# A change to a kernel

A Trainium2 kernel in Tile for eight cores. Each change is traced through the code before it is run; then its result is given, and at the end why.

## The reference

~~~python
import numpy as np
import jax
import jax.numpy as jnp
def _softmax(x, axis=-1):
    return jax.nn.softmax(x, axis=axis)
def _gelu(x):
    return jax.nn.gelu(x, approximate=True)
def _silu(x):
    return jax.nn.silu(x)
def _sigmoid(x):
    return jax.nn.sigmoid(x)
def _layernorm(x, axis=-1, eps=1e-5):
    m = jnp.mean(x, axis=axis, keepdims=True)
    v = jnp.var(x, axis=axis, keepdims=True)
    return (x - m) / jnp.sqrt(v + eps)
def _scatter_add(tgt, idx, src, axis=0):
    return tgt.at[idx].add(src)
def _segment_sum(src, seg, n):
    return jax.ops.segment_sum(src, seg, n)
kernel_name = 'mk_conv_seq_d1_conv_nhwc512_0f6552'
def setup_float32(seed: int = 0):
    np.random.seed(seed)
    _w = jnp.asarray
    def _rec_inputs():
        import jax
        import jax.numpy as jnp
        _gk = jax.random.key(0)
        x = -0.0001748 + 1 * jax.random.normal(jax.random.fold_in(_gk, 1), (16, 30, 30, 512), jnp.float32)
        return x
    x = _rec_inputs()
    def _L0_conv_setup():
        import jax, jax.numpy as jnp
        import numpy as np
        D_MODEL = 512
        NUM_HEADS = 8
        BIAS_SIZE = 2 * 30 - 1
        LN_EPS = 1e-05
        def _spatial_bias_matrix(spatial_bias, H, W):
            idx = jnp.arange(H * W)
            hh, ww = (idx // W, idx % W)
            dist = jnp.abs(hh[:, None] - hh[None, :]) + jnp.abs(ww[:, None] - ww[None, :])
            return spatial_bias[:, 0][dist]
        key = jax.random.key(0)
        ks = jax.random.split(key, 12)
        d = D_MODEL
        s = 1.0 / np.sqrt(d)
        inp = {'x': jax.random.normal(ks[0], (16, 30, 30, d), dtype=jnp.float32), 'wq': jax.random.normal(ks[1], (d, d), dtype=jnp.float32) * s, 'bq': jnp.zeros((d,), jnp.float32), 'wk': jax.random.normal(ks[2], (d, d), dtype=jnp.float32) * s, 'bk': jnp.zeros((d,), jnp.float32), 'wv': jax.random.normal(ks[3], (d, d), dtype=jnp.float32) * s, 'bv': jnp.zeros((d,), jnp.float32), 'wo': jax.random.normal(ks[4], (d, d), dtype=jnp.float32) * s, 'bo': jnp.zeros((d,), jnp.float32), 'ln_gamma': jnp.ones((d,), jnp.float32), 'ln_beta': jnp.zeros((d,), jnp.float32), 'spatial_bias': jax.random.normal(ks[5], (BIAS_SIZE, BIAS_SIZE), dtype=jnp.float32) * 0.02}
        return inp
    _L0_conv_all = _L0_conv_setup()
    _L0_conv_in = {k: v for k, v in _L0_conv_all.items() if k in ('wq', 'bq', 'wk', 'bk', 'wv', 'bv', 'wo', 'bo', 'ln_gamma', 'ln_beta', 'spatial_bias', )}
    del _L0_conv_all
    return {
        "x": x,
        "L0_conv_wq": _L0_conv_in["wq"],
        "L0_conv_bq": _L0_conv_in["bq"],
        "L0_conv_wk": _L0_conv_in["wk"],
        "L0_conv_bk": _L0_conv_in["bk"],
        "L0_conv_wv": _L0_conv_in["wv"],
        "L0_conv_bv": _L0_conv_in["bv"],
        "L0_conv_wo": _L0_conv_in["wo"],
        "L0_conv_bo": _L0_conv_in["bo"],
        "L0_conv_ln_gamma": _L0_conv_in["ln_gamma"],
        "L0_conv_ln_beta": _L0_conv_in["ln_beta"],
        "L0_conv_spatial_bias": _L0_conv_in["spatial_bias"],
    }
def reference_float32(x, L0_conv_wq, L0_conv_bq, L0_conv_wk, L0_conv_bk, L0_conv_wv, L0_conv_bv, L0_conv_wo, L0_conv_bo, L0_conv_ln_gamma, L0_conv_ln_beta, L0_conv_spatial_bias):
    import jax
    import jax.numpy as jnp
    def _L0_conv_ref(x, wq, bq, wk, bk, wv, bv, wo, bo, ln_gamma, ln_beta, spatial_bias):
        import jax, jax.numpy as jnp
        import numpy as np
        D_MODEL = 512
        NUM_HEADS = 8
        BIAS_SIZE = 2 * 30 - 1
        LN_EPS = 1e-05
        def _spatial_bias_matrix(spatial_bias, H, W):
            idx = jnp.arange(H * W)
            hh, ww = (idx // W, idx % W)
            dist = jnp.abs(hh[:, None] - hh[None, :]) + jnp.abs(ww[:, None] - ww[None, :])
            return spatial_bias[:, 0][dist]
        B, H, W, d_model = x.shape
        S = H * W
        d_k = d_model // NUM_HEADS
        x_seq = x.reshape(B, S, d_model)
        def proj(w, b):
            return (x_seq @ w + b).reshape(B, S, NUM_HEADS, d_k).transpose(0, 2, 1, 3)
        q = proj(wq, bq)
        k = proj(wk, bk)
        v = proj(wv, bv)
        scores = jnp.einsum('bhqd,bhkd->bhqk', q, k) / jnp.sqrt(jnp.float32(d_k))
        scores = scores + _spatial_bias_matrix(spatial_bias, H, W)[None, None]
        attn = jax.nn.softmax(scores, axis=-1)
        ctx = jnp.einsum('bhqk,bhkd->bhqd', attn, v)
        ctx = ctx.transpose(0, 2, 1, 3).reshape(B, S, d_model)
        out = ctx @ wo + bo
        resid = out + x_seq
        mu = jnp.mean(resid, axis=-1, keepdims=True)
        var = jnp.mean((resid - mu) ** 2, axis=-1, keepdims=True)
        out = (resid - mu) * jax.lax.rsqrt(var + LN_EPS) * ln_gamma + ln_beta
        return out.reshape(B, H, W, d_model)
    def _gn(v, G=32, eps=1e-5):
        B_, H_, W_, C_ = v.shape
        g = v.reshape(B_, H_, W_, G, C_ // G)
        m = jnp.mean(g, axis=(1, 2, 4), keepdims=True)
        s = jnp.var(g, axis=(1, 2, 4), keepdims=True)
        return ((g - m) / jnp.sqrt(s + eps)).reshape(v.shape)
    def _ln_c(v, eps=1e-6):
        m = jnp.mean(v, axis=-1, keepdims=True)
        s = jnp.var(v, axis=-1, keepdims=True)
        return (v - m) / jnp.sqrt(s + eps)
    def _ln_t(v, eps=1e-5):
        m = jnp.mean(v, axis=-1, keepdims=True)
        s = jnp.var(v, axis=-1, keepdims=True)
        return (v - m) / jnp.sqrt(s + eps)
    def _to_tokens(v):
        B_, H_, W_, C_ = v.shape
        return v.reshape(B_, H_ * W_, C_)
    def _from_tokens(t, like):
        return t.reshape(like.shape)
    x = _L0_conv_ref(x, L0_conv_wq, L0_conv_bq, L0_conv_wk, L0_conv_bk, L0_conv_wv, L0_conv_bv, L0_conv_wo, L0_conv_bo, L0_conv_ln_gamma, L0_conv_ln_beta, L0_conv_spatial_bias)
    return x
_drawn_inputs = setup_float32
def setup_float32(seed=0):
    import zlib
    import numpy as np
    out = dict(_drawn_inputs(seed))
    spreads = {'L0_conv_bq': (0.0, 0.8),
     'L0_conv_bk': (0.0, 2.0),
     'L0_conv_bv': (0.0, 0.1),
     'L0_conv_bo': (0.0, 0.1),
     'L0_conv_ln_gamma': (1.0, 0.2),
     'L0_conv_ln_beta': (0.0, 0.1)}
    factors = {'L0_conv_spatial_bias': 39.002}
    for name, (base, spread) in spreads.items():
        noise = np.random.default_rng([zlib.crc32(name.encode()), seed]).standard_normal(out[name].shape)
        drawn = base * np.exp(spread * noise) if base else spread * noise
        out[name] = jnp.asarray(drawn.astype(out[name].dtype))
    for name, factor in factors.items():
        out[name] = (out[name] * factor).astype(out[name].dtype)
    return out
def setup_inputs():
    return {k: jnp.asarray(v).astype(jnp.bfloat16) for k, v in setup_float32(0).items()}
def reference(**inputs):
    out = reference_float32(**{k: v.astype(jnp.float32) for k, v in inputs.items()})
    return jax.tree.map(lambda v: v.astype(jnp.bfloat16), out)
~~~

## The kernel

This version passes the check below.

~~~python
import numpy as np
import concourse.bass as bass
import concourse.masks as masks
from concourse import mybir
from concourse.libnrt import ArmIdentity, get_dma_mask_from_physical
ACT = mybir.ActivationFunctionType
OP = mybir.AluOpType
BF = mybir.dt.bfloat16
F32 = mybir.dt.float32
EPS = 1e-5
NTOK, D, NKT, G = 900, 512, 7, 30
CN = 450
QT = [(0, 128), (128, 128), (256, 128), (384, 66)]
def input_shard_spec():
    return {"x": (("core_a", "core_b", "hbm"), None, None, None)}
def _rank_table():
    arms = [ArmIdentity(k, n=128) for k in range(128)]
    return {a.logical: a for a in arms}
def kernel(tc, ins, outs):
    nc = tc.nc
    x = ins["x"][:].rearrange("b h w d -> (b h w) d")
    out = outs[0][:].rearrange("b h w d -> (b h w) d")
    W = {n: ins[f"L0_conv_w{n}"] for n in "qkvo"}
    B = {n: ins[f"L0_conv_b{n}"] for n in "qkvo"}
    sbias = ins["L0_conv_spatial_bias"]
    by_rank = _rank_table()
    PE, DVE, ACTE, POOL, SP = nc.tensor, nc.vector, nc.scalar, nc.gpsimd, nc.sync
    import contextlib
    with contextlib.ExitStack() as es:
        cst = es.enter_context(tc.tile_pool(name="cst", bufs=1))
        ppool = es.enter_context(tc.tile_pool(name="pp", bufs=24))
        wk2 = es.enter_context(tc.tile_pool(name="wk2", bufs=2))
        wk3 = es.enter_context(tc.tile_pool(name="wk3", bufs=3))
        ps_sc = es.enter_context(tc.tile_pool(name="ps_sc", bufs=2, space=bass.MemoryType.PSUM))
        ps_av = es.enter_context(tc.tile_pool(name="ps_av", bufs=2, space=bass.MemoryType.PSUM))
        ps_m = es.enter_context(tc.tile_pool(name="ps_m", bufs=2, space=bass.MemoryType.PSUM))
        dr = es.enter_context(tc.tile_pool(name="dr", bufs=1, space=bass.MemoryType.DRAM))
        land = dr.tile([8, 2 * NTOK, D], BF, name="land", addr_space="Local")
        HT = dr.tile([G, 59 * G], BF, name="HT", addr_space="Local")
        xn = [cst.tile([128, 8, D], BF, name=f"xn{b}") for b in range(2)]
        wt = {n: cst.tile([128, 4, D], BF, name=f"w{n}") for n in "qkvo"}
        z = cst.tile([G, G], BF, name="z")
        ACTE.dma_start(out=z[:], in_=bass.AP(sbias, 0, [[59, G], [59, G]]))
        def load_x(b, eng):
            for c in range(2):
                for qt, (q0, p) in enumerate(QT):
                    r0 = b * NTOK + c * CN + q0
                    eng.dma_start(out=xn[b][:p, c * 4 + qt, :], in_=x[r0:r0 + p, :])
        load_x(0, SP)
        for n in "qkv":
            ACTE.dma_start(out=wt[n][:], in_=W[n][:, :].rearrange("(t p) o -> p t o", p=128))
        bqk = {}
        for n in "qk":
            raw = cst.tile([128, 4], BF, name=f"b{n}r")
            POOL.dma_start(out=raw[:], in_=B[n][:].rearrange("(t p) -> p t", p=128))
            bqk[n] = cst.tile([128, 4], F32, name=f"b{n}f")
            DVE.tensor_copy(bqk[n][:], raw[:])
        bc = {}
        def bcast(name, src):
            t = cst.tile([128, D], BF, name=name)
            POOL.dma_start(out=t[:], in_=bass.AP(src, 0, [[0, 128], [1, D]]))
            bc[name] = t
        bcast("bv", B["v"])
        ident = cst.tile([128, 128], BF, name="ident")
        masks.make_identity(nc, ident[:])
        pm = np.zeros((G, 59), np.float32)
        for a in range(59):
            pm[abs(a - 29), a] = 1
        perm = cst.tile([G, 59], BF, name="perm")
        POOL.dma_start(out=perm[:], in_=nc.inline_tensor(pm, name="permc")[:, :])
        zp = ps_m.tile([59, G], F32, name="m")
        PE.matmul(zp[:], perm[:], z[:], start=True, stop=True)
        r = cst.tile([59, 59], BF, name="rtab")
        DVE.tensor_copy(r[:, 29:59], zp[:])
        DVE.tensor_copy(bass.AP(r[:].tensor, r[:].offset + 28, [list(r[:].ap[0]), [-1, 29]]), zp[:, 1:30])
        hm = cst.tile([59, G, G], BF, name="hm")
        DVE.tensor_copy(hm[:], bass.AP(r[:].tensor, r[:].offset + 29, [list(r[:].ap[0]), [-1, G], [1, G]]))
        hta = HT[:]
        ACTE.dma_start(out=bass.AP(hta.tensor, hta.offset, [[G, 59], [59 * G, G], [1, G]]), in_=hm[:])
        E = cst.tile([128, NKT, NTOK], BF, name="E")
        EL = cst.tile([32, NTOK], BF, name="EL")
        def load_E(t, eng):
            k, end = t * 128, t * 128 + 128
            while k < end:
                kh, kw = divmod(k, G)
                n = min(G - kw, end - k)
                eng.dma_start(
                    out=E[k - t * 128:k - t * 128 + n, t, :],
                    in_=bass.AP(hta.tensor, hta.offset + kw * 59 * G + (29 - kh) * G, [[59 * G, n], [1, NTOK]]))
                k += n
        for t in range(NKT):
            load_E(t, ACTE if t < 2 else SP)
        for h in range(8):
            SP.dma_start(out=EL[4 * h:4 * h + 4, :],
                         in_=bass.AP(hta.tensor, hta.offset + 26 * 59 * G, [[59 * G, 4], [1, NTOK]]))
        SP.dma_start(out=wt["o"][:], in_=W["o"][:, :].rearrange("(t p) o -> p t o", p=128))
        load_x(1, SP)
        bcast("bo", B["o"])
        bcast("ga", ins["L0_conv_ln_gamma"])
        bcast("be", ins["L0_conv_ln_beta"])
        mk = np.zeros((32, 8), np.float32)
        for h in range(8):
            mk[4 * h:4 * h + 4, h] = 1
        mask = cst.tile([32, 8], F32, name="mask")
        POOL.dma_start(out=mask[:], in_=nc.inline_tensor(mk, name="hmask")[:, :])
        neghalf = cst.tile([128, 1], F32, name="neghalf")
        POOL.memset(neghalf[:], -0.5)
        xT = [cst.tile([128, 4, NTOK], BF, name=f"xT{b}") for b in range(2)]
        QTt = [[cst.tile([128, NTOK], BF, name=f"Q{b}{j}") for j in range(4)] for b in range(2)]
        KTt = [[cst.tile([128, NTOK], BF, name=f"K{b}{j}") for j in range(4)] for b in range(2)]
        V = [cst.tile([128, NKT, 8, 66], BF, name=f"V{b}") for b in range(2)]
        VL = [cst.tile([128, 8, 66], BF, name=f"VL{b}") for b in range(2)]
        KL = [cst.tile([128, 4, 128], BF, name=f"KL{b}") for b in range(2)]
        PL = [cst.tile([128, CN], BF, name=f"PL{c}") for c in range(2)]
        R = cst.tile([128, 16, 8], F32, name="R")
        for b in range(2):
            POOL.memset(KL[b][:], 0.0)
            POOL.memset(VL[b][:], 0.0)
            POOL.memset(V[b][:, :, :, 64:65], 1.0)
            POOL.memset(PL[b][:], 0.0)
        POOL.memset(R[:], 1.0)
        def t_x(b, i):
            c, qt = divmod(i, 4)
            q0, p = QT[qt]
            ps = ps_m.tile([128, 4, 128], BF, name="m")
            for d in range(4):
                PE.transpose(ps[:, d, :p], xn[b][:p, i, 128 * d:128 * d + 128], ident[:p, :p])
            DVE.tensor_copy(xT[b][:, :, c * CN + q0:c * CN + q0 + p], ps[:, :, :p])
            POOL.tensor_tensor(xn[b][:p, i, :], xn[b][:p, i, :], bc["bo"][:p, :], OP.add)
        def proj(b, n, j, h):
            dst = (QTt if n == "q" else KTt)[b][j]
            ps = ps_m.tile([128, 512], F32, name="m")
            for d in range(4):
                PE.matmul(ps[:, :CN], wt[n][:, d, 128 * j:128 * j + 128], xT[b][:, d, h * CN:h * CN + CN],
                          start=d == 0, stop=d == 3)
            o = dst[:, h * CN:h * CN + CN]
            if n == "q":
                ACTE.activation(o, ps[:, :CN], ACT.Identity, bias=bqk[n][:, j:j + 1])
            else:
                DVE.tensor_scalar(o, ps[:, :CN], bqk[n][:, j:j + 1], None, OP.add)
                if h == 1:
                    for e in range(2):
                        POOL.tensor_copy(KL[b][64 * e:64 * e + 64, j, 8 * j + 4 * e:8 * j + 4 * e + 4],
                                         dst[64 * e:64 * e + 64, 896:900])
        bvv = bc["bv"][:].rearrange("p (h d) -> p h d", h=8)
        def vproj(b, t):
            ps = ps_m.tile([128, 512], F32, name="m")
            for d in range(4):
                PE.matmul(ps[:], xT[b][:, d, 128 * t:128 * t + 128], wt["v"][:, d, :], start=d == 0, stop=d == 3)
            DVE.tensor_tensor(V[b][:, t, :, 0:64], ps[:].rearrange("p (h d) -> p h d", h=8), bvv, OP.add)
        def vleft(b):
            xl = wk2.tile([128, 4, 32, 4], BF, name="xl")
            POOL.tensor_copy(xl[:], xT[b][:, :, 896:900].unsqueeze(2).to_broadcast([128, 4, 32, 4]))
            ps = ps_m.tile([128, 512], F32, name="m")
            for d in range(4):
                PE.matmul(ps[:], xl[:, d, :, :].rearrange("p a b -> p (a b)"), wt["v"][:, d, :], start=d == 0, stop=d == 3)
            tmp = wk2.tile([32, 8, 64], F32, name="vltmp")
            DVE.tensor_tensor(tmp[:], ps[0:32, :].rearrange("p (h d) -> p h d", h=8), bvv[0:32], OP.add)
            DVE.tensor_tensor(VL[b][0:32, :, 0:64], tmp[:], mask[:].unsqueeze(2).to_broadcast([32, 8, 64]), OP.mult)
            DVE.tensor_copy(VL[b][0:32, :, 64:65], mask[:].unsqueeze(2))
        def sleft(b, c):
            ps = ps_m.tile([128, 512], F32, name="m")
            for j in range(4):
                PE.matmul(ps[:, :CN], KL[b][:, j, :], QTt[b][j][:, c * CN:c * CN + CN], start=j == 0, stop=j == 3)
            p = PL[c]
            ACTE.activation(p[0:32, :], ps[0:32, :CN], ACT.Exp, scale=0.125)
            DVE.tensor_tensor(p[0:32, :], p[0:32, :], EL[:, c * CN:c * CN + CN], OP.mult)
        P = {}
        def score(u, kt):
            b, c, j = u
            ps = ps_sc.tile([128, 2, 512], F32, name="sc")
            for h in range(2):
                PE.matmul(ps[:, h, :CN], KTt[b][j][64 * h:64 * h + 64, 128 * kt:128 * kt + 128],
                          QTt[b][j][64 * h:64 * h + 64, c * CN:c * CN + CN], start=True, stop=True)
            p = ppool.tile([128, 2, CN], BF, name="P")
            P[u, kt] = p
            ACTE.activation(p[:], ps[:, :, :CN], ACT.Exp, scale=0.125)
            eng = POOL if kt in (2, 5) else DVE
            eng.tensor_tensor(p[:], p[:], E[:, kt, c * CN:c * CN + CN].unsqueeze(1).to_broadcast([128, 2, CN]), OP.mult)
        ctx = {}
        ctxT = {}
        uidx = {}
        def av(u, half):
            b, c, j = u
            if half == 0:
                ctx[u] = wk2.tile([128, 4, 128], BF, name="ctx")
            ps = ps_av.tile([128, 2, 2, 65], F32, name="av")
            for qi in range(2):
                q0, m = QT[2 * half + qi]
                PE.matmul(ps[:m, qi, :, :], PL[c][:, q0:q0 + m], VL[b][:, 2 * j:2 * j + 2, 0:65],
                          start=qi == 0, stop=False, skip_group_check=True)
            for qi in range(2):
                q0, m = QT[2 * half + qi]
                for h in range(2):
                    for kt in range(NKT):
                        PE.matmul(ps[:m, qi, h, :], P[u, kt][:, h, q0:q0 + m], V[b][:, kt, 2 * j + h, 0:65],
                                  start=False, stop=kt == NKT - 1, skip_group_check=True)
            ui = (b * 2 + c) * 4 + j
            rr = R[:, ui, 4 * half:4 * half + 4].rearrange("p (a h) -> p a h", a=2)
            groups = [(0, 2, 128)] if half == 0 else [(0, 1, 128), (1, 2, 66)]
            for a0, a1, m in groups:
                DVE.reciprocal(rr[:m, a0:a1, :], ps[:m, a0:a1, :, 64])
                DVE.tensor_tensor(
                    ctx[u][:m, 2 * half + a0:2 * half + a1, :].rearrange("p a (h d) -> p a h d", h=2),
                    ps[:m, a0:a1, :, 0:64],
                    rr[:m, a0:a1, :].unsqueeze(3).to_broadcast([m, a1 - a0, 2, 64]), OP.mult)
        def ctr(u):
            b, c, j = u
            if (b, c) not in ctxT:
                ctxT[b, c] = wk2.tile([128, 4, CN], BF, name="ctxT")
            ps = ps_m.tile([128, 512], BF, name="m")
            for qt, (q0, m) in enumerate(QT):
                PE.transpose(ps[:, q0:q0 + m], ctx[u][:m, qt, :], ident[:m, :m])
            DVE.tensor_copy(ctxT[b, c][:, j, :], ps[:, :CN])
        O = {}
        def oproj(b, c, qt):
            q0, m = QT[qt]
            if qt == 0:
                O[b, c] = (wk2.tile([128, 3, D], BF, name="o3"), wk2.tile([128, D], BF, name="o1"))
            ps = ps_m.tile([128, 512], F32, name="m")
            for j in range(4):
                PE.matmul(ps[:m, :], ctxT[b, c][:, j, q0:q0 + m], wt["o"][:, j, :], start=j == 0, stop=j == 3)
            rt = wk3.tile([128, D], F32, name="rt")
            DVE.tensor_tensor(rt[:m, :], ps[:m, :], xn[b][:m, c * 4 + qt, :], OP.add)
            st = wk3.tile([128, 6], F32, name="st")
            DVE.bn_stats(st[:m, :], rt[:m, :])
            mv = wk3.tile([128, 2], F32, name="mv")
            DVE.bn_aggr(mv[:m, :], st[:m, :])
            rs = wk3.tile([128, 1], F32, name="rs")
            POOL.tensor_scalar(rs[:m, :], mv[:m, 1:2], EPS, None, OP.add)
            POOL.tensor_tensor(rs[:m, :], rs[:m, :], neghalf[:m, :], OP.pow)
            yt = wk3.tile([128, D], BF, name="yt")
            DVE.tensor_scalar(yt[:m, :], rt[:m, :], mv[:m, 0:1], rs[:m, :], OP.subtract, OP.mult)
            o = O[b, c][0][:m, qt, :] if qt < 3 else O[b, c][1][:m, :]
            POOL.tensor_tensor(yt[:m, :], yt[:m, :], bc["ga"][:m, :], OP.mult)
            POOL.tensor_tensor(o, yt[:m, :], bc["be"][:m, :], OP.add)
        def send(cc, b, c):
            i = b * 2 + c
            o3, o1 = O[b, c]
            r0 = b * NTOK + c * CN
            for arm in tc.SwitchCoreId([mybir.EngineType.Pool, mybir.EngineType.SP], n=128):
                rank = arm.logical % 8
                base = arm.logical - rank
                if rank == 0:
                    if i == 0:
                        cc.wait_entry_barrier(synchronizes=[land[:]])
                    SP.dma_start(out=out[r0:r0 + 384, :].rearrange("(t p) d -> p t d", p=128), in_=o3[:])
                    SP.dma_start(out=out[r0 + 384:r0 + CN, :], in_=o1[:66, :])
                    cnt = sum(2 * get_dma_mask_from_physical(by_rank[base + k].pa.phys, arm.pa.phys).bit_count()
                              for k in range(1, 8))
                    cc.wait_inc(cc.sems[i], cnt, acquire=[land[:]])
                    for k in range(1, 8):
                        s0 = k * 2 * NTOK + r0
                        SP.dma_start(out=out[s0:s0 + CN, :], in_=land[k, r0:r0 + CN, :])
                else:
                    dst = by_rank[base].pa
                    kw = dict(remote_sem=cc.sems[i], pid=dst.pnc, routing_id=dst.rid,
                              dma_engine_mask=get_dma_mask_from_physical(arm.pa.phys, dst.phys))
                    cc.remote_dma(land[rank, r0:r0 + 384, :].rearrange("(t p) d -> p t d", p=128), o3[:], **kw)
                    cc.remote_dma(land[rank, r0 + 384:r0 + CN, :], o1[:66, :], **kw)
        units = [(b, c, j) for b in range(2) for c in range(2) for j in range(4)]
        kts = [(u, k) for u in units for k in range(NKT)]
        bursts = [kts[i:i + 2] for i in range(0, len(kts), 2)]
        unit_end = {u: (7 * i + 6) // 2 for i, u in enumerate(units)}
        unit_start = {u: (7 * i) // 2 for i, u in enumerate(units)}
        with tc.collective(replica_groups=[list(range(8))], shared_outs=[land[:]], sems=4) as cc:
            for t in range(NKT):
                pass
            with tc.manual_schedule(engines={mybir.EngineType.PE}):
                for i in range(8):
                    t_x(0, i)
                for h in range(2):
                    proj(0, "q", 0, h)
                    proj(0, "k", 0, h)
                for t in range(NKT):
                    ACTE.activation(E[:, t, :], E[:, t, :], ACT.Exp)
                ACTE.activation(EL[:], EL[:], ACT.Exp)
                F = []
                def add(dl, early, cost, fn, *a):
                    F.append((dl, early, cost, fn, a))
                def qk(b, j, dl, early):
                    for h in range(2):
                        add(dl, early, 0.95, proj, b, "k", j, h)
                    for h in range(2):
                        add(dl, early, 0.95, proj, b, "q", j, h)
                def after(u, lag):
                    return unit_end[u] + lag
                for j in range(1, 4):
                    qk(0, j, unit_start[(0, 0, j)] - 1, 0)
                for t in range(NKT):
                    add(unit_end[(0, 0, 1)], 0, 1.08, vproj, 0, t)
                add(unit_end[(0, 0, 1)], 0, 1.08, vleft, 0)
                for i in range(8):
                    add(unit_start[(0, 1, 2)], unit_start[(0, 0, 2)], 0.27, t_x, 1, i)
                for j in range(4):
                    qk(1, j, unit_start[(1, 0, j)] - 1, 0)
                for t in range(NKT):
                    add(unit_end[(1, 0, 1)], 0, 1.08, vproj, 1, t)
                add(unit_end[(1, 0, 1)], 0, 1.08, vleft, 1)
                for b in range(2):
                    for c in range(2):
                        add(unit_end[(b, c, 0)] + (7 if c == 0 else 2), unit_start[(b, c, 0)], 0.95, sleft, b, c)
                for u in units:
                    b, c, j = u
                    lag = 8 if (c == 0 and j == 0) else 7
                    dl = unit_end[u] + lag
                    add(dl, unit_end[u] + 1, 1.1, av, u, 0)
                    add(dl + 0.1, unit_end[u] + 1, 1.1, av, u, 1)
                    add(dl + 1.2, unit_end[u] + 2, 0.27, ctr, u)
                    if j == 3:
                        for qt in range(4):
                            add(dl + 4 + 3 * qt, unit_end[u] + 3, 1.08, oproj, b, c, qt)
                        add(dl + 4 + 9.5, unit_end[u] + 4, 0.0, send, cc, b, c)
                F.sort(key=lambda f: f[0])
                total = sum(f[2] for f in F)
                nb = len(bursts)
                done = 0.0
                for i, bu in enumerate(bursts):
                    for u, k in bu:
                        score(u, k)
                    target = total * (i + 1) / nb
                    while F:
                        forced = F[0][0] <= i
                        cand = next((f for f in F if f[1] <= i), None)
                        if forced:
                            f = F[0]
                        elif cand is not None and done < target and cand[0] < 10 ** 6:
                            f = cand
                        else:
                            break
                        F.remove(f)
                        done += f[2]
                        f[3](*f[4])
                for f in F:
                    f[3](*f[4])
~~~

## The check

Each version is built for the chip and then run in the instruction-level simulator with its race detector on. The run must end, and the outputs must be finite and agree with the reference within bounds. A version can fail by a data race, a semaphore race, a deadlock, NaN or inf, wrong values, a read of memory that it has not written, or a refusal by the build. The simulator fills memory that was never written with NaN and refuses most reads of bytes that still belong to an earlier tile. Tile gives a tile its slot at its first write; tiles of one tag take their slots in the order in which the code first writes them, while other ready work may be reordered; a deadlock over slots is found when the kernel is built.

## Change 1, to the kernel above

~~~diff
--- before.py
+++ after.py
@@ -32,8 +32,7 @@
         wk2 = es.enter_context(tc.tile_pool(name="wk2", bufs=2))
         wk3 = es.enter_context(tc.tile_pool(name="wk3", bufs=3))
         ps_sc = es.enter_context(tc.tile_pool(name="ps_sc", bufs=2, space=bass.MemoryType.PSUM))
-        ps_av = es.enter_context(tc.tile_pool(name="ps_av", bufs=2, space=bass.MemoryType.PSUM))
-        ps_m = es.enter_context(tc.tile_pool(name="ps_m", bufs=2, space=bass.MemoryType.PSUM))
+        ps_m = es.enter_context(tc.tile_pool(name="ps_m", bufs=4, space=bass.MemoryType.PSUM))
         dr = es.enter_context(tc.tile_pool(name="dr", bufs=1, space=bass.MemoryType.DRAM))
         land = dr.tile([8, 2 * NTOK, D], BF, name="land", addr_space="Local")
         HT = dr.tile([G, 59 * G], BF, name="HT", addr_space="Local")
@@ -43,68 +42,74 @@
         ACTE.dma_start(out=z[:], in_=bass.AP(sbias, 0, [[59, G], [59, G]]))
         def load_x(b, eng):
             for c in range(2):
-                for qt, (q0, p) in enumerate(QT):
-                    r0 = b * NTOK + c * CN + q0
-                    eng.dma_start(out=xn[b][:p, c * 4 + qt, :], in_=x[r0:r0 + p, :])
+                r0 = b * NTOK + c * CN
+                eng.dma_start(out=xn[b][:, c * 4:c * 4 + 3, :],
+                              in_=x[r0:r0 + 384, :].rearrange("(t p) d -> p t d", p=128))
+                eng.dma_start(out=xn[b][:66, c * 4 + 3, :], in_=x[r0 + 384:r0 + CN, :])
         load_x(0, SP)
-        for n in "qkv":
-            ACTE.dma_start(out=wt[n][:], in_=W[n][:, :].rearrange("(t p) o -> p t o", p=128))
+        def load_w(n, eng):
+            eng.dma_start(out=wt[n][:], in_=W[n][:, :].rearrange("(t p) o -> p t o", p=128))
+        load_w("q", ACTE)
+        load_w("k", ACTE)
+        load_w("v", SP)
+        warm = cst.tile([128, 512], BF, name="warm")
+        DVE.memset(warm[:], 0.0)
+        ident = cst.tile([128, 128], BF, name="ident")
+        masks.make_identity(nc, ident[:])
         bqk = {}
         for n in "qk":
             raw = cst.tile([128, 4], BF, name=f"b{n}r")
             POOL.dma_start(out=raw[:], in_=B[n][:].rearrange("(t p) -> p t", p=128))
             bqk[n] = cst.tile([128, 4], F32, name=f"b{n}f")
             DVE.tensor_copy(bqk[n][:], raw[:])
+        perm = cst.tile([G, 59], BF, name="perm")
+        POOL.memset(perm[:], 0.0)
+        for sgn in (1, -1):
+            POOL.affine_select(out=perm[:], in_=perm[:], compare_op=OP.not_equal, fill=1.0,
+                               base=-29 * sgn, pattern=[[sgn, 59]], channel_multiplier=-1)
         bc = {}
-        def bcast(name, src):
+        def bcast(name, src, eng):
             t = cst.tile([128, D], BF, name=name)
-            POOL.dma_start(out=t[:], in_=bass.AP(src, 0, [[0, 128], [1, D]]))
+            eng.dma_start(out=t[:], in_=bass.AP(src, 0, [[0, 128], [1, D]]))
             bc[name] = t
-        bcast("bv", B["v"])
-        ident = cst.tile([128, 128], BF, name="ident")
-        masks.make_identity(nc, ident[:])
-        pm = np.zeros((G, 59), np.float32)
-        for a in range(59):
-            pm[abs(a - 29), a] = 1
-        perm = cst.tile([G, 59], BF, name="perm")
-        POOL.dma_start(out=perm[:], in_=nc.inline_tensor(pm, name="permc")[:, :])
-        zp = ps_m.tile([59, G], F32, name="m")
-        PE.matmul(zp[:], perm[:], z[:], start=True, stop=True)
-        r = cst.tile([59, 59], BF, name="rtab")
-        DVE.tensor_copy(r[:, 29:59], zp[:])
-        DVE.tensor_copy(bass.AP(r[:].tensor, r[:].offset + 28, [list(r[:].ap[0]), [-1, 29]]), zp[:, 1:30])
-        hm = cst.tile([59, G, G], BF, name="hm")
-        DVE.tensor_copy(hm[:], bass.AP(r[:].tensor, r[:].offset + 29, [list(r[:].ap[0]), [-1, G], [1, G]]))
-        hta = HT[:]
-        ACTE.dma_start(out=bass.AP(hta.tensor, hta.offset, [[G, 59], [59 * G, G], [1, G]]), in_=hm[:])
+        bcast("bv", B["v"], POOL)
+        mask = cst.tile([32, 8], F32, name="mask")
+        POOL.memset(mask[:], 1.0)
+        POOL.affine_select(out=mask[:], in_=mask[:], compare_op=OP.is_ge, fill=0.0,
+                           base=0, pattern=[[-4, 8]], channel_multiplier=1)
+        POOL.affine_select(out=mask[:], in_=mask[:], compare_op=OP.is_ge, fill=0.0,
+                           base=3, pattern=[[4, 8]], channel_multiplier=-1)
+        neghalf = cst.tile([128, 1], F32, name="neghalf")
+        POOL.memset(neghalf[:], -0.5)
         E = cst.tile([128, NKT, NTOK], BF, name="E")
         EL = cst.tile([32, NTOK], BF, name="EL")
-        def load_E(t, eng):
-            k, end = t * 128, t * 128 + 128
-            while k < end:
-                kh, kw = divmod(k, G)
-                n = min(G - kw, end - k)
-                eng.dma_start(
-                    out=E[k - t * 128:k - t * 128 + n, t, :],
-                    in_=bass.AP(hta.tensor, hta.offset + kw * 59 * G + (29 - kh) * G, [[59 * G, n], [1, NTOK]]))
-                k += n
-        for t in range(NKT):
-            load_E(t, ACTE if t < 2 else SP)
-        for h in range(8):
-            SP.dma_start(out=EL[4 * h:4 * h + 4, :],
-                         in_=bass.AP(hta.tensor, hta.offset + 26 * 59 * G, [[59 * G, 4], [1, NTOK]]))
-        SP.dma_start(out=wt["o"][:], in_=W["o"][:, :].rearrange("(t p) o -> p t o", p=128))
-        load_x(1, SP)
-        bcast("bo", B["o"])
-        bcast("ga", ins["L0_conv_ln_gamma"])
-        bcast("be", ins["L0_conv_ln_beta"])
-        mk = np.zeros((32, 8), np.float32)
-        for h in range(8):
-            mk[4 * h:4 * h + 4, h] = 1
-        mask = cst.tile([32, 8], F32, name="mask")
-        POOL.dma_start(out=mask[:], in_=nc.inline_tensor(mk, name="hmask")[:, :])
-        neghalf = cst.tile([128, 1], F32, name="neghalf")
-        POOL.memset(neghalf[:], -0.5)
+        hta = HT[:]
+        def bias_table():
+            zp = ps_m.tile([59, G], F32, name="m")
+            PE.matmul(zp[:], perm[:], z[:], start=True, stop=True)
+            r = cst.tile([59, 59], BF, name="rtab")
+            ACTE.activation(r[:, 29:59], zp[:], ACT.Exp)
+            DVE.tensor_copy(bass.AP(r[:].tensor, r[:].offset + 28, [list(r[:].ap[0]), [-1, 29]]), r[:, 30:59])
+            hm = cst.tile([59, G, G], BF, name="hm")
+            DVE.tensor_copy(hm[:], bass.AP(r[:].tensor, r[:].offset + 29, [list(r[:].ap[0]), [-1, G], [1, G]]))
+            SP.dma_start(out=bass.AP(hta.tensor, hta.offset, [[G, 59], [59 * G, G], [1, G]]), in_=hm[:])
+            for t in range(NKT):
+                k, end = t * 128, t * 128 + 128
+                while k < end:
+                    kh, kw = divmod(k, G)
+                    n = min(G - kw, end - k)
+                    SP.dma_start(
+                        out=E[k - t * 128:k - t * 128 + n, t, :],
+                        in_=bass.AP(hta.tensor, hta.offset + kw * 59 * G + (29 - kh) * G, [[59 * G, n], [1, NTOK]]))
+                    k += n
+            for h in range(8):
+                SP.dma_start(out=EL[4 * h:4 * h + 4, :],
+                             in_=bass.AP(hta.tensor, hta.offset + 26 * 59 * G, [[59 * G, 4], [1, NTOK]]))
+            load_x(1, SP)
+            bcast("bo", B["o"], SP)
+            load_w("o", SP)
+            bcast("ga", ins["L0_conv_ln_gamma"], SP)
+            bcast("be", ins["L0_conv_ln_beta"], SP)
         xT = [cst.tile([128, 4, NTOK], BF, name=f"xT{b}") for b in range(2)]
         QTt = [[cst.tile([128, NTOK], BF, name=f"Q{b}{j}") for j in range(4)] for b in range(2)]
         KTt = [[cst.tile([128, NTOK], BF, name=f"K{b}{j}") for j in range(4)] for b in range(2)]
@@ -125,8 +130,15 @@
             ps = ps_m.tile([128, 4, 128], BF, name="m")
             for d in range(4):
                 PE.transpose(ps[:, d, :p], xn[b][:p, i, 128 * d:128 * d + 128], ident[:p, :p])
-            DVE.tensor_copy(xT[b][:, :, c * CN + q0:c * CN + q0 + p], ps[:, :, :p])
-            POOL.tensor_tensor(xn[b][:p, i, :], xn[b][:p, i, :], bc["bo"][:p, :], OP.add)
+            o = xT[b][:, :, c * CN + q0:c * CN + q0 + p]
+            if b == 0 and i % 2:
+                ACTE.copy(o, ps[:, :, :p])
+            else:
+                DVE.tensor_copy(o, ps[:, :, :p])
+        def add_bo(b):
+            for i in range(8):
+                p = QT[i % 4][1]
+                POOL.tensor_tensor(xn[b][:p, i, :], xn[b][:p, i, :], bc["bo"][:p, :], OP.add)
         def proj(b, n, j, h):
             dst = (QTt if n == "q" else KTt)[b][j]
             ps = ps_m.tile([128, 512], F32, name="m")
@@ -134,14 +146,14 @@
                 PE.matmul(ps[:, :CN], wt[n][:, d, 128 * j:128 * j + 128], xT[b][:, d, h * CN:h * CN + CN],
                           start=d == 0, stop=d == 3)
             o = dst[:, h * CN:h * CN + CN]
-            if n == "q":
+            if n == "q" or b + j > 0:
                 ACTE.activation(o, ps[:, :CN], ACT.Identity, bias=bqk[n][:, j:j + 1])
             else:
                 DVE.tensor_scalar(o, ps[:, :CN], bqk[n][:, j:j + 1], None, OP.add)
-                if h == 1:
-                    for e in range(2):
-                        POOL.tensor_copy(KL[b][64 * e:64 * e + 64, j, 8 * j + 4 * e:8 * j + 4 * e + 4],
-                                         dst[64 * e:64 * e + 64, 896:900])
+            if n == "k" and h == 1:
+                for e in range(2):
+                    POOL.tensor_copy(KL[b][64 * e:64 * e + 64, j, 8 * j + 4 * e:8 * j + 4 * e + 4],
+                                     dst[64 * e:64 * e + 64, 896:900])
         bvv = bc["bv"][:].rearrange("p (h d) -> p h d", h=8)
         def vproj(b, t):
             ps = ps_m.tile([128, 512], F32, name="m")
@@ -184,7 +196,8 @@
             b, c, j = u
             if half == 0:
                 ctx[u] = wk2.tile([128, 4, 128], BF, name="ctx")
-            ps = ps_av.tile([128, 2, 2, 65], F32, name="av")
+            pst = ps_m.tile([128, 512], F32, name="m")
+            ps = pst[:, 0:260].rearrange("p (a h d) -> p a h d", a=2, h=2)
             for qi in range(2):
                 q0, m = QT[2 * half + qi]
                 PE.matmul(ps[:m, qi, :, :], PL[c][:, q0:q0 + m], VL[b][:, 2 * j:2 * j + 2, 0:65],
@@ -216,7 +229,7 @@
         def oproj(b, c, qt):
             q0, m = QT[qt]
             if qt == 0:
-                O[b, c] = (wk2.tile([128, 3, D], BF, name="o3"), wk2.tile([128, D], BF, name="o1"))
+                O[b, c] = cst.tile([128, 4, D], BF, name=f"o{b}{c}")
             ps = ps_m.tile([128, 512], F32, name="m")
             for j in range(4):
                 PE.matmul(ps[:m, :], ctxT[b, c][:, j, q0:q0 + m], wt["o"][:, j, :], start=j == 0, stop=j == 3)
@@ -226,55 +239,65 @@
             DVE.bn_stats(st[:m, :], rt[:m, :])
             mv = wk3.tile([128, 2], F32, name="mv")
             DVE.bn_aggr(mv[:m, :], st[:m, :])
-            rs = wk3.tile([128, 1], F32, name="rs")
-            POOL.tensor_scalar(rs[:m, :], mv[:m, 1:2], EPS, None, OP.add)
-            POOL.tensor_tensor(rs[:m, :], rs[:m, :], neghalf[:m, :], OP.pow)
+            rs = wk3.tile([128, 2], F32, name="rs")
+            POOL.tensor_scalar(rs[:m, 0:1], mv[:m, 1:2], EPS, None, OP.add)
+            POOL.tensor_tensor(rs[:m, 0:1], rs[:m, 0:1], neghalf[:m, :], OP.pow)
+            DVE.scalar_tensor_tensor(rs[:m, 1:2], mv[:m, 0:1], -1.0, rs[:m, 0:1], OP.mult, OP.mult)
             yt = wk3.tile([128, D], BF, name="yt")
-            DVE.tensor_scalar(yt[:m, :], rt[:m, :], mv[:m, 0:1], rs[:m, :], OP.subtract, OP.mult)
-            o = O[b, c][0][:m, qt, :] if qt < 3 else O[b, c][1][:m, :]
-            POOL.tensor_tensor(yt[:m, :], yt[:m, :], bc["ga"][:m, :], OP.mult)
-            POOL.tensor_tensor(o, yt[:m, :], bc["be"][:m, :], OP.add)
-        def send(cc, b, c):
-            i = b * 2 + c
-            o3, o1 = O[b, c]
-            r0 = b * NTOK + c * CN
+            ACTE.activation(yt[:m, :], rt[:m, :], ACT.Identity, bias=rs[:m, 1:2], scale=rs[:m, 0:1])
+            DVE.tensor_tensor(yt[:m, :], yt[:m, :], bc["ga"][:m, :], OP.mult)
+            DVE.tensor_tensor(O[b, c][:m, qt, :], yt[:m, :], bc["be"][:m, :], OP.add)
+        PIECES = [(0, 0, 0, 4), (0, 1, 0, 4), (1, 0, 0, 4), (1, 1, 0, 2), (1, 1, 2, 4)]
+        outk = out.rearrange("(k r) d -> k r d", k=8)
+        def send(cc, i):
+            b, c, t0, t1 = PIECES[i]
+            o = O[b, c]
+            r0 = b * NTOK + c * CN + QT[t0][0]
+            full = t1 if t1 < 4 else 3
+            nf = (full - t0) * 128
+            n = nf + (66 if t1 == 4 else 0)
             for arm in tc.SwitchCoreId([mybir.EngineType.Pool, mybir.EngineType.SP], n=128):
                 rank = arm.logical % 8
                 base = arm.logical - rank
                 if rank == 0:
                     if i == 0:
                         cc.wait_entry_barrier(synchronizes=[land[:]])
-                    SP.dma_start(out=out[r0:r0 + 384, :].rearrange("(t p) d -> p t d", p=128), in_=o3[:])
-                    SP.dma_start(out=out[r0 + 384:r0 + CN, :], in_=o1[:66, :])
-                    cnt = sum(2 * get_dma_mask_from_physical(by_rank[base + k].pa.phys, arm.pa.phys).bit_count()
+                    SP.dma_start(out=out[r0:r0 + nf, :].rearrange("(t p) d -> p t d", p=128), in_=o[:, t0:full, :])
+                    if t1 == 4:
+                        SP.dma_start(out=out[r0 + nf:r0 + n, :], in_=o[:66, 3, :])
+                    cnt = sum((1 + (t1 == 4)) *
+                              get_dma_mask_from_physical(by_rank[base + k].pa.phys, arm.pa.phys).bit_count()
                               for k in range(1, 8))
                     cc.wait_inc(cc.sems[i], cnt, acquire=[land[:]])
-                    for k in range(1, 8):
-                        s0 = k * 2 * NTOK + r0
-                        SP.dma_start(out=out[s0:s0 + CN, :], in_=land[k, r0:r0 + CN, :])
+                    SP.dma_start(out=outk[1:8, r0:r0 + n, :], in_=land[1:8, r0:r0 + n, :])
                 else:
                     dst = by_rank[base].pa
                     kw = dict(remote_sem=cc.sems[i], pid=dst.pnc, routing_id=dst.rid,
                               dma_engine_mask=get_dma_mask_from_physical(arm.pa.phys, dst.phys))
-                    cc.remote_dma(land[rank, r0:r0 + 384, :].rearrange("(t p) d -> p t d", p=128), o3[:], **kw)
-                    cc.remote_dma(land[rank, r0 + 384:r0 + CN, :], o1[:66, :], **kw)
+                    cc.remote_dma(land[rank, r0:r0 + nf, :].rearrange("(t p) d -> p t d", p=128), o[:, t0:full, :], **kw)
+                    if t1 == 4:
+                        cc.remote_dma(land[rank, r0 + nf:r0 + n, :], o[:66, 3, :], **kw)
         units = [(b, c, j) for b in range(2) for c in range(2) for j in range(4)]
         kts = [(u, k) for u in units for k in range(NKT)]
         bursts = [kts[i:i + 2] for i in range(0, len(kts), 2)]
         unit_end = {u: (7 * i + 6) // 2 for i, u in enumerate(units)}
         unit_start = {u: (7 * i) // 2 for i, u in enumerate(units)}
-        with tc.collective(replica_groups=[list(range(8))], shared_outs=[land[:]], sems=4) as cc:
-            for t in range(NKT):
-                pass
+        with tc.collective(replica_groups=[list(range(8))], shared_outs=[land[:]], sems=5) as cc:
             with tc.manual_schedule(engines={mybir.EngineType.PE}):
+                wp = ps_m.tile([128, 512], F32, name="m")
                 for i in range(8):
+                    PE.matmul(wp[:], warm[:, 0:128], warm[:], start=True, stop=True)
+                for i in range(4):
+                    t_x(0, i)
+                bias_table()
+                for i in range(4, 8):
                     t_x(0, i)
                 for h in range(2):
-                    proj(0, "q", 0, h)
                     proj(0, "k", 0, h)
-                for t in range(NKT):
-                    ACTE.activation(E[:, t, :], E[:, t, :], ACT.Exp)
-                ACTE.activation(EL[:], EL[:], ACT.Exp)
+                    if h == 0:
+                        proj(0, "q", 0, h)
+                proj(0, "q", 0, 1)
+                add_bo(0)
                 F = []
                 def add(dl, early, cost, fn, *a):
                     F.append((dl, early, cost, fn, a))
@@ -292,6 +315,7 @@
                 add(unit_end[(0, 0, 1)], 0, 1.08, vleft, 0)
                 for i in range(8):
                     add(unit_start[(0, 1, 2)], unit_start[(0, 0, 2)], 0.27, t_x, 1, i)
+                add(unit_start[(0, 1, 2)] + 0.5, unit_start[(0, 1, 2)], 0.0, add_bo, 1)
                 for j in range(4):
                     qk(1, j, unit_start[(1, 0, j)] - 1, 0)
                 for t in range(NKT):
@@ -310,7 +334,9 @@
                     if j == 3:
                         for qt in range(4):
                             add(dl + 4 + 3 * qt, unit_end[u] + 3, 1.08, oproj, b, c, qt)
-                        add(dl + 4 + 9.5, unit_end[u] + 4, 0.0, send, cc, b, c)
+                        for i, (pb, pc, t0, t1) in enumerate(PIECES):
+                            if (pb, pc) == (b, c):
+                                add(dl + 4 + 3 * t1 - 2.5, unit_end[u] + 4, 0.0, send, cc, i)
                 F.sort(key=lambda f: f[0])
                 total = sum(f[2] for f in F)
                 nb = len(bursts)
~~~

### Trace

1. The diff, hunk by hunk.
 - Pools: `ps_av` is removed, `ps_m` goes from 2 to 4 bufs.
 - Loads: `load_x` becomes two DMAs per c; `load_w`; new `warm`; `perm` and `mask` built by `affine_select`; `bcast` takes an engine.
 - Bias: `bias_table()` applies Exp to `rtab`, fills HT, E and EL, then loads x1, bo, wo, ga, be on SP.
 - `t_x`: odd i of b=0 evicted by ACT; bo addition moved to `add_bo`.
 - `proj`: k evicted by ACT unless b=j=0; KL copy moved out of the else.
 - `av`: uses a tag "m" bank, view `pst[:, 0:260]`.
 - `oproj`: O is one `cst` tile [128,4,D] per (b,c); normalization by `scale`/`bias` on ACT; gamma and beta on DVE.
 - `send`: five PIECES, `sems=5`, one landing copy over k=1..7.
 - Prologue: eight warm matmuls, new order, no exp of E/EL; `add_bo(1)` and the pieces are queued.

2. PSUM. `ps_sc` tile [128,2,512] F32 is 4096 B, 2 banks, times 2 bufs is 4 banks. `ps_m` is 4 banks. The total is exactly 8, the number the Trainium skill's PSUM page gives.

3. SBUF. Growth: `warm` 1024 B, four O tiles 4×4096=16384, less o3/o1 2×4096=8192. Total in bytes:
 - xn 16384, wt 16384, bc 4096, ident/perm/rtab/hm and small tiles about 2440, E+EL 14400, xT 14400, Q+K 28800, V 14784, VL 2112, KL 2048, PL 1800, R 512, warm 1024, O 16384: 135568.
 - ppool 24×1800=43200; wk2 2×(1024+2048+1024+3600)=15392; wk3 3×(2048+24+8+8+1024)=9336.
 Sum 203496 against about 208 KiB. About 9.5 KB remains, and rounding tiles to 32 B costs about 1.5 KB. It fits.

4. Do the generated constants equal the old tables? For `perm`, sgn=1 the tested value is a−29−p, zero at p=a−29; sgn=−1 gives 29−a−p, zero at p=29−a. `not_equal` keeps the input elsewhere, so ones land at p=|a−29|: a=0 gives 29, a=29 gives 0, a=58 gives 29. For `mask`, p−4h≥0 and 3+4h−p≥0 leave ones at p=4h..4h+3. Both match; POOL touches only SBUF here.

5. Is the bias exponentiated exactly once? `ACTE.activation(r[:, 29:59], zp[:], ACT.Exp)` does it, and both later exps of E and EL are gone. The mirror writes columns 28 down to 0 from `r[:, 30:59]`, columns 30..58: no overlap of input and output, and column 28 gets 30, column 0 gets 58. The new read of r is ordered after ACT's write by Tile. E is then exp(bias), as the multiply in `score` needs. HT offsets are unchanged; t=6 ends at key 895, EL covers 896..899 through kw=26, kh=29.

6. Are names and bytes written before their readers? `bc["bo"]`, `bc["ga"]`, `bc["be"]` and `wt["o"]` appear in `bias_table`, called after t_x(0,3); `add_bo(0)` and every `oproj` follow it. `bvv` needs only `bc["bv"]`, still made at top level. `load_x`: 384 rows fill slots c*4..c*4+2, 66 rows fill slot c*4+3, and `t_x` reads only :66 there. `z` is loaded before `zp`. `warm` is memset before the matmuls; `wp` is never read, so its contents do not matter.

7. Could `add_bo(1)` come before a transpose of x1? The t_x deadlines are unit_start[(0,1,2)]=21 with early 7; add_bo has deadline 21.5 and early 21. Sorted order and the early test both put all eight t_x first. The first b=1 oproj comes much later. The POOL write after the PE read of xn is an ordinary tracked dependency.

8. Does `proj` still supply KL? `if n == "k" and h == 1` is now common to both evictions, so every j copies 896:900, inside the h=1 output 450..899. ACT takes bias `bqk` [128,1] F32. Prologue order k0,q0,k1,q1 follows t_x 0..7, so xT is complete.

9. `av` in a shared bank: 260 = 2·2·65, so the view has the old shape; it occupies 1040 B of one bank. The first matmul has m=128 in both halves (q0=0 or 256) and `start=qi == 0`, clearing the whole bank across all four quadrants. The qi=1 matmul with start=False finds clear bits and overwrites, so stale bits from other "m" tiles cannot leak in. The Trainium skill's PSUM page states that zero region. Only written columns and :m rows are read.

10. Can the merged four slots deadlock? PE order is code order. The new F entries cost 0.0, so `done` and the PE sequence are unchanged, including when the 24 P slots are freed. For "m" tiles, each consumer needs only earlier work: `av` writing `ctx` needs ctr(u−2), earlier; `ctr` for (1,0), deadline 40.2, needs oproj(0,0,3), deadline 33; for (1,1), 53.2 against 47. O no longer rotates. `rt` is released by ACT, which needs rs from POOL and DVE, not later PE work. A P slot awaited by a score's Exp is freed by an av already placed before it in PE order. ACT's new evictions belong to earlier code, and only PE is under manual order. No cycle is visible.

11. Normalization: rs0=(var+eps)^−0.5, rs1=(mean·−1)·rs0, yt=rt·rs0+rs1, equal to (rt−mean)·rs0. The `scalar_tensor_tensor` inputs both start at partition 0, so the two-quadrant hang on the VectorE page does not apply. `rs` column 1 is written before ACT reads it.

12. Sends. Pieces 0–2: nf=384, n=450. Piece 3: t0=0,t1=2 gives 256 rows and no tail. Piece 4: r0 advances 256, nf=128, n=194, tail 128..193. Together they cover 450 rows. The count is one mask popcount per remote DMA, doubled only when t1==4; the senders issue exactly one or two. Indices 0..4 fit `sems=5`, each piece having its own semaphore, so no other piece's increments can satisfy a wait.

13. Does a send precede its data? Piece deadlines are dl+4+3·t1−2.5: t1=2 gives dl+7.5, after oproj qt=1 at dl+7; t1=4 gives dl+13.5, after qt=3 at dl+13. Early is one burst later than oproj's. Piece 3 reads o slots 0:2 while qt=2 and 3 write slots 2 and 3: disjoint bytes. `outk` splits 14400 rows into 8×1800, matching `land[1:8]`; land[0] is never read. The long copy has outer size 7 and large contiguous runs, far from any descriptor limit.

14. No fault was found. The riskiest new access is the accumulating `av` group in a bank shared with every other "m" tile; the whole-bank clear by `start=qi == 0` at m=128 closes it. Remaining doubt lies in unseen builder checks and the slot scheduling of the merged tag. The forecast is a pass.

Verdict before the run: it passes the check (chance of passing: 86 in 100).

### Result

The version passed the check.

## Why change 1 passed

A near version gave wrong values:

~~~text
AssertionError: relative error 6.966198e-02 > 2e-2
assert 0.06966198143473545 < 0.02
~~~

From that version to this one:

~~~diff
--- before.py
+++ after.py
@@ -299,5 +299,4 @@
                 proj(0, "q", 0, 1)
                 add_bo(0)
-                add_bo(1)
                 F = []
                 def add(dl, early, cost, fn, *a):
@@ -317,4 +316,5 @@
                 for i in range(8):
                     add(unit_start[(0, 1, 2)], unit_start[(0, 0, 2)], 0.27, t_x, 1, i)
+                add(unit_start[(0, 1, 2)] + 0.5, unit_start[(0, 1, 2)], 0.0, add_bo, 1)
                 for j in range(4):
                     qk(1, j, unit_start[(1, 0, j)] - 1, 0)
~~~

Each image's `xn[b]` has two readers that need different contents. `t_x` transposes raw x for the projections, while `oproj` adds `xn[b]` as the residual and needs x plus bo. The earlier kernel kept these apart inside `t_x`, where the POOL add followed that slice's transposes. This change moves the addition into `add_bo`, so the order in which calls are traced decides the value.

The rule comes from the code and Tile's dependency tracking: Tile orders conflicting accesses as written, so an addition written too early is cleanly synchronized yet wrong. The line that keeps it right is `add(unit_start[(0, 1, 2)] + 0.5, unit_start[(0, 1, 2)], 0.0, add_bo, 1)`. The eight `t_x(1, i)` entries have deadline 21; this entry has deadline 21.5 and cannot start before burst 21, where forced `t_x` entries go first.

The near version called `add_bo(1)` right after `add_bo(0)`, before any `t_x(1, i)`. Image 1's q, k and v were then projected from x plus bo, while its residual stayed right. That fits the finite error `6.966198e-02 > 2e-2` rather than a race report. `add_bo(0)` was harmless there because all eight `t_x(0, i)` precede it.

On a chip. No chip run of this version is shown, and a pass in the simulator leaves that open.

The trace in hindsight. The forecast was right. Step 7 decided it: it asks whether `add_bo(1)` could precede a transpose of x1 and closes that with deadlines 21 and 21.5, which recount correctly (unit index 6, 7·6//2 = 21).

The SBUF sum of 203496, the ctxT deadlines 40.2/33 and 53.2/47, and the piece sizes all recount.

Step 10 asserted without counting that each P slot is freed by an av already placed; the burst costs support it at the tight units, (0,0,0) and (1,0,0), where the second half is taken at bursts 11 and 39. Step 14 named the shared av bank as riskiest, although the near failure lay in step 7. The result settles the builder and merged-slot doubts for the simulator only.

To carry over. When an in-place update is split from the reader that needed the old contents and queued separately, check by the queue's keys that every such reader is traced before it and every reader of the new contents after it.
